# A change to a kernel

A Trainium2 kernel in raw Bass. Each change is traced through the code before it is run; then its result is given, and at the end why.

## The inputs

The reference program's inputs, by name, type and shape:

~~~text
x: float32 [2, 512, 128]
ctx_1024: float32 [2, 77, 128]
g_xattn: float32 [4]
g_ffn: float32 [4]
L0_xattn_Wq: float32 [128, 128]
L0_xattn_Wk: float32 [128, 128]
L0_xattn_Wv: float32 [128, 128]
L0_xattn_Wp: float32 [128, 128]
L0_xattn_focusing_factor: float32 []
L0_ffn_norm_weight: float32 [128]
L0_ffn_router_weight: float32 [16, 128]
L0_ffn_router_bias: float32 [16]
L0_ffn_fc1_weight: float32 [16, 512, 128]
L0_ffn_fc1_bias: float32 [16, 512]
L0_ffn_fc2_weight: float32 [16, 128, 512]
L0_ffn_fc2_bias: float32 [16, 128]
L1_xattn_Wq: float32 [128, 128]
L1_xattn_Wk: float32 [128, 128]
L1_xattn_Wv: float32 [128, 128]
L1_xattn_Wo: float32 [128, 128]
L1_xattn_pre_g: float32 [128]
L1_xattn_pre_b: float32 [128]
L1_xattn_ln_g: float32 [128]
L1_xattn_ln_b: float32 [128]
L1_ffn_Wq: float32 [128, 128]
L1_ffn_bq: float32 [128]
L1_ffn_Wk: float32 [128, 128]
L1_ffn_bk: float32 [128]
L1_ffn_Wv: float32 [128, 128]
L1_ffn_bv: float32 [128]
L1_ffn_Wo: float32 [128, 128]
L1_ffn_bo: float32 [128]
L1_ffn_Wg: float32 [128, 8]
L1_ffn_bg: float32 [8]
L1_ffn_W1: float32 [8, 128, 512]
L1_ffn_b1: float32 [8, 512]
L1_ffn_W2: float32 [8, 512, 128]
L1_ffn_b2: float32 [8, 128]
L1_ffn_g1: float32 [128]
L1_ffn_be1: float32 [128]
L1_ffn_g2: float32 [128]
L1_ffn_be2: float32 [128]
L2_xattn_W_q: float32 [128, 128]
L2_xattn_W_k: float32 [128, 128]
L2_xattn_W_v: float32 [128, 128]
L2_xattn_W_o: float32 [128, 128]
L2_xattn_b_o: float32 [128]
L2_ffn_router_w: float32 [128, 9]
L2_ffn_router_b: float32 [9]
L2_ffn_w1: float32 [8, 128, 512]
L2_ffn_w2: float32 [8, 512, 128]
L3_xattn_ln_gamma: float32 [128]
L3_xattn_ln_beta: float32 [128]
L3_xattn_w_q: float32 [128, 1024]
L3_xattn_w_kv: float32 [128, 2048]
L3_xattn_w_out: float32 [1024, 128]
L3_xattn_b_out: float32 [128]
L3_xattn_gate: float32 [1]
L3_ffn_w_router: float32 [128, 8]
L3_ffn_w1: float32 [8, 128, 512]
L3_ffn_b1: float32 [8, 512]
L3_ffn_w2: float32 [8, 512, 128]
L3_ffn_b2: float32 [8, 128]
~~~

## The kernel

This version passes the check below. Parts that the changes do not touch are left out, as marked.

~~~python
from contextlib import ExitStack
import numpy as np
import concourse.bass as bass
from concourse import mybir
F32 = mybir.dt.float32
BF16 = mybir.dt.bfloat16
U32 = mybir.dt.uint32
ALU = mybir.AluOpType
ACT = mybir.ActivationFunctionType
AX = mybir.AxisListType
P = 128
D = 128
B = 2
N = 512
T = B * N
NT = T // P
HT = NT // B
C = 77
F = 512
FC = F // P
SLOTS = 64
E0 = 16
E = 8
PAIRS = E0 // 2
KEEP = 5
EPS = 1e-5
RING = 6
UB = 5
UW = UB * P
UK = 8 * C
CROSS_KEPT = 12000
UNITS0, QUERIES0, VW0 = {1: 0, 2: NT, 3: 3 * NT}, {1: 0, 2: B, 3: 2 * B}, {1: 0, 2: B, 3: 3 * B}
UPW = 2 * F + FC
BLOCKS = 15
ALL = B * BLOCKS
LATER = BLOCKS - E
LAST = 5
ROWS = BLOCKS * P + N
NEG = -3.0e38
W_PARTS = [("ctxT", B * C), ("L0_WqT", D), ("L0_WkT", D), ("L0_WvT", D), ("L0_WpT", D), ("L0_routerT", 32), ("router_b", 1),
           ("L1x_Wq", D), ("L1x_Wk", D), ("L1x_Wv", D), ("L1x_Wo", D),
           ("L1f_Wq", D), ("L1f_WqR", D), ("L1f_Wk", D), ("L1f_WkR", D), ("L1f_Wv", D), ("L1f_Wo", D),
           ("L1f_Wg", E), ("L2x_WqT", D), ("L2x_Wk", D), ("L2x_Wv", D), ("L2x_Wo", D), ("L2f_router", E + 1),
           ("L3x_wqT", 1024), ("L3x_wk", 1024), ("L3x_wv", 1024), ("L3x_wout", 1024), ("L3f_router", E),
           ("pre_g", 1), ("pre_b", 1), ("L3_gamma", 1), ("L3_beta", 1),
           ("norm_col", 1), ("bq", 1), ("bqR", 1), ("bk", 1), ("bkR", 1)]
R_PARTS = [("g_xattn", 4), ("g_ffn", 4), ("gate", 1), ("focus", 1), ("ln_g", D), ("ln_b", D),
           ("bv", D), ("bo", D), ("g1", D), ("be1", D), ("g2", D), ("be2", D), ("bg", E),
           ("L2_bo", D), ("L2_router_b", E + 1), ("b_out", D)]
C_PARTS = [("ident", P), ("mask16", 16), ("mask8", 8), ("mask2", 2), ("blocks", D), ("order8", 8), ("order9", 9),
           ("own16", 16), ("cos", N), ("sin", N), ("iota", SLOTS // 2), ("pairsel", PAIRS * P), ("earlier", P), ("same", P),
           ("tri", P // 2), ("ones16", P // 2), ("base8", E), ("over8", E), ("later", 7), ("spare", HT), ("last_id", LAST), ("count128", P), ("fills", 3)]
def columns(parts):
    at, out = 0, {}
    for name, n in parts:
        out[name] = (at, n)
        at += n
    return out, at
W_AT, W_COLS = columns(W_PARTS)
W_FIRST = W_AT["L1x_Wq"][0]
R_AT, R_COLS = columns(R_PARTS)
R_FIRST = R_AT["ln_g"][0]
C_AT, C_COLS = columns(C_PARTS)
C_FIRST = C_AT["cos"][0]
def shape_constants():
    c = np.zeros((P, C_COLS), np.float32)
    def put(name, a):
        at, n = C_AT[name]
        c[0:a.shape[0], at:at + n] = a
# ... lines 70 to 84 left out
    sel = np.zeros((E0, PAIRS, P))
    for pair in range(PAIRS):
        for m in range(P):
            sel[2 * pair + m // SLOTS, pair, m] = 1
# ... lines 89 to 91 left out
    put("pairsel", sel.reshape(E0, PAIRS * P))
# ... lines 93 to 96 left out
    slots = np.tile(1 + np.arange(SLOTS, dtype=np.float32), (P, 1)).view(np.uint32) >> 16
# ... lines 98 to 107 left out
def build(nc, wpack, rpack, cpack, ones_in, ctx_rows, x_in, up0, up, b_l0, b2_l1, b2_l3, scratch, rows, out):
    with ExitStack() as ctx:
        def sb(name, shape, dt=F32):
            return ctx.enter_context(nc.sbuf_tensor(name, shape, dt))
        sems = {}
        def sem(name):
            if name not in sems:
                sems[name] = ctx.enter_context(nc.semaphore(name))
            return sems[name]
        Wt = sb("Wt", [P, W_COLS])
        Rt = sb("Rt", [P, R_COLS])
        Ct = sb("Ct", [P, C_COLS])
        CX = sb("CX", [C, B, D])
        B0 = sb("B0", [E0, D])
        B2 = sb("B2", [E, 2, D])
        RINGW = sb("RINGW", [P, RING, UPW])
# ... lines 124 to 154 left out
        BIG = sb("BIG", [P, 22528])
        PS = ctx.enter_context(nc.psum_tensor("PS", [P, 8, 512], F32))
        def w(name, a=0, b=None):
            at, n = W_AT[name]
            return Wt[:, at + a:at + (n if b is None else b)]
        def r(name, rows=P):
            at, n = R_AT[name]
            return Rt[0:rows, at:at + n]
        def c(name, rows=P):
            at, n = C_AT[name]
            return Ct[0:rows, at:at + n]
        ident = c("ident")
        big_at = [0]
        def big(rows, cols, dt=F32):
            n = cols if dt == F32 else (cols + 1) // 2
            a = BIG[0:rows, big_at[0]:big_at[0] + n]
            big_at[0] += n
            assert big_at[0] <= 22528, big_at[0]
            return a if dt == F32 else a.bitcast(dt)
        big_at[0] = 0
        KF = big(C, B * D).rearrange("p (b d) -> p b d", b=B)
        FW = B * D + B * N
        FALL = [big(P, FW) for _ in range(2)]
        FPARTS = ((C, 0, B * D), (P, B * D, B * D + N), (P, B * D + N, FW))
        FT = [[a[0:rows, lo:hi] for a in FALL] for rows, lo, hi in FPARTS]
        FR = [big(P, FW, BF16).rearrange("p (a f) -> p a f", f=D) for _ in range(4)]
        VA = big(C, B * (D + 2)).rearrange("p (b d) -> p b d", b=B)
        KVM = big(P, B * (D + 16)).rearrange("p (b d) -> p b d", b=B)
        QF = big(P, T).rearrange("p (t d) -> p t d", t=NT)
        QT = big(P, T)
        big_at[0] = 0
        LG, LW, ONESR = (big(P, T // 4) for _ in range(3))
        OVER, EVEN, OVERC, EVENC = (big(P, T // 4) for _ in range(4))
        TOP = big(P, SLOTS)
        TOPS = big(E0, 4 * SLOTS)
        M8 = big(E0, 8)
        BOUND, TOTALS = big(P, 1), big(P, 2)
        S0 = big(P, NT * T, BF16).rearrange("p (t s) -> p t s", t=NT)
        S0T = big(P, PAIRS * T, BF16).rearrange("p (q t) -> p q t", q=PAIRS)
        XP = big(P, NT * 3 * D, BF16).rearrange("p (t i d) -> p t i d", t=NT, i=3)
        WP = big(P, NT * 48, BF16).rearrange("p (t i e) -> p t i e", t=NT, i=3)
        XET = YT
# ... lines 197 to 202 stand in the diff
            vt = [big(P, B * units * UW).rearrange("p (b u w) -> p b u w", b=B, u=units) for _ in range(2 if k == 3 else 1)]
            raw = [big(P, chunks * B * C).rearrange("p (c b k) -> p c b k", c=chunks, b=B) for _ in range(2)]
            end = big_at[0]
            if k > 1:
                big_at[0] = CROSS_KEPT
            kt = big(P, B * heads * C).rearrange("p (b h k) -> p b h k", b=B, h=heads)
            vw = big(P, B * units * UW).rearrange("p (b u i d) -> p b u i d", b=B, u=units, i=UB)
            if k == 1:
                big_at[0] = 0
            sc = [big(P, UW) for _ in range(4)]
            pt = [big(P, UW) for _ in range(3)]
            x = dict(vt=vt, raw=raw, kt=kt, vw=vw, sc=sc, pt=pt)
            if k > 1:
                assert end <= CROSS_KEPT
# ... lines 217 to 222 stand in the diff
        QS = big(75, 16 * T, BF16).rearrange("p (h t) -> p h t", h=16)
        KS = big(75, 16 * T, BF16).rearrange("p (h t) -> p h t", h=16)
        VS = big(P, NT * 16 * 32).rearrange("p (t h d) -> p t h d", t=NT, h=16)
        flat_acc = ACC[:, :, :].rearrange("p t d -> p (t d)")
        PIE = [RINGW[:, j, 0:512].bitcast(BF16) for j in range(6)]
        PR = [a[:, n * N:(n + 1) * N] for a in (YT[:, :], flat_acc) for n in (0, 1)] + [big(P, N) for _ in range(4)]
        TURNED = [RG[:, :], RK[:, :]]
        flat_y = Y[:, :, :].rearrange("p t d -> p (t d)")
        PARTS = [[RG[:, :], flat_y[:, 0:N], flat_y[:, N:2 * N]], [RK[:, :], YT[:, 0:N], YT[:, N:2 * N]]]
        JUNK = [TMP[:, :], flat_y[:, 0:N], flat_y[:, N:2 * N]]
        def high(a):
            return a.bitcast(BF16).rearrange("p (n i) -> p n i", i=2)[:, :, 1]
        def big_from(at, rows, cols):
            big_at[0] = at
            return big(rows, cols)
        big_at[0] = 1024
        XT = [big(P, FC * P) for _ in range(2)]
        HBLK = [big(P, FC * P).rearrange("p (c s) -> p c s", c=FC) for _ in range(2)]
        YS = [YT[:, n * D:(n + 1) * D] for n in range(4)]
        XS1 = big_from(7000, P, BLOCKS * D).rearrange("p (n d) -> p n d", n=BLOCKS)
        XS2 = big_from(21504, P, LATER * D).rearrange("p (n d) -> p n d", n=LATER)
        PLACED = [ACC[:, 0:HT, :], ACC[:, HT:NT, :], Y[:, 0:HT, :], YT[:, N:2 * N].rearrange("p (e r) -> p e r", e=HT)]
        SGR = big_from(12000, P, 4 * N)
# ... lines 246 to 249 left out
        YG = {kb: big_from(at, P, HT * 2 * D).rearrange("p (t i d) -> p t i d", t=HT, i=2) for kb, at in YG_AT.items()}
        def rows_in(k, lo, hi):
            if k == 1:
                return XS1[:, lo:hi, :]
            return Y[:, lo:hi, :] if hi <= E else XS2[:, lo - E:hi - E, :]
# ... lines 255 to 279 left out
        FS = sb("FS", [P, 3, 12])
        MPB = sb("MPB", [P, HT, 3, 4], BF16)
        def bc(ap, n, axis):
            a = ap.unsqueeze(axis)
            shape = list(a.shape)
            shape[axis] = n
            return a.to_broadcast(shape)
# ... lines 287 to 290 left out
        ROUTE = [Route(b) for b in range(B)]
# ... lines 292 to 294 left out
            return range(4 * (g % 4), min(4 * (g % 4) + 4, BLOCKS))
        def routed(k):
            return E + 1 if k == 2 else E
        def route(k, b):
            return B * (k - 1) + b
        ROUTER = {1: "L1f_Wg", 2: "L2f_router", 3: "L3f_router"}
        GATED = {1: 0, 3: B}
        TURN_AT, LOGITS_AT, RANK_AT = {1: 1, 2: 0, 3: 0}, {1: 3, 2: 1, 3: 1}, {1: 6, 2: 4, 3: 4}
        COMB_AT = {1: (8, 12), 3: (15, 19)}
        PREPARE_AT, SCORED_AT = {1: (9,), 2: (4, 6, 8)}, {1: (14, 16, 18), 2: (10, 12, 14)}
        VW_AT, NEXT_AT = {1: (19, 21, 23, 25), 2: (16, 18, 20, 22)}, {1: 27, 2: 25}
        RETURN_AT, ROWS_AT = {1: (20, 22, 24, 25), 2: (21, 23, 24), 3: (23,)}, {1: 11, 2: 15, 3: 15}
        LATER_TURN = {1: 2, 4: 12, 5: 17}
        SPLIT_AT, SHARES_AT = 9, 14
        OWN_NORMS = 4
        SCORED0 = {2: 0, 3: 3}
        NORM_OF = {(2, 1): 16, (2, 0): 17, (3, 1): 20, (3, 0): 21}
        APPLY_STEP, BIAS_STEP = {2: 6, 3: 6}, 10
        def turn_at(k, g):
            if k > 1 and g in LATER_TURN:
                return LATER_TURN[g]
            first = BLOCKS * (g // 4) + group_of(g).start
            before = BLOCKS * ((g - 1) // 4) + group_of(g - 1).start
            return max(before, first - 4) + (k == 1 and g == 4)
# ... lines 319 to 333 stand in the diff
        QK_BANKS = ((0, 2), (6, 0))
        LAST_MAX = [(5, 3), (5, 4), (5, 5), (5, 6), (5, 7), (6, 0), (6, 1), (6, 2)]
        AHEAD = 4
        def MAX_AHEAD(g, p):
            if g == 0:
                units = range(AHEAD + 2 * p, AHEAD + 2 * p + 2) if p < 4 else range(AHEAD + 4 + p, AHEAD + 5 + p)
                return [(1 + i // 8, i % 8) for i in units]
            if (g, p) in LAST_MAX:
                return [(7, LAST_MAX.index((g, p)))]
            return [(g + 2, p)] if g < 5 else []
        HOOK_AT = {1: 0, 2: 3, 3: 3}
        TURN_STEP = {1: 2, 2: 7, 3: 7}
        QUERY_STEP = 3
        HALF_STEP = 13
        class Steps:
            def __init__(self, eng, s):
                self.eng, self.s, self.n, self.told = eng, s, 0, {}
            def do(self, ins):
                ins.then_inc(self.s, 1)
                self.n += 1
                self.eng.wait_ge(self.s, self.n)
            def settle(self, name):
                self.told[name] = self.told.get(name, 0) + 1
                self.eng.wait_ge(sem(name), self.told[name])
            def counted(self, name, n):
                self.told[name] += n
            def mark(self, ins):
                ins.then_inc(self.s, 1)
                self.n += 1
                return self.n
            def until(self, count):
                self.eng.wait_ge(self.s, count)
        FOCUS_AT = {"ln": 0, "sum": 3, "exp": 6, "scaled": 9}
        L0_AT = {"kv": 0, "q": 1, "sums": 3, "y": 5, "o": 7, "logits": 9}
        block = ctx.enter_context(nc.Block())
# ... lines 369 to 390 stand in the diff
            def spill(b, which):
                blocks = scratch[which].rearrange("(i j p) t -> i j p t", i=3, j=3)
                for n in range(3):
                    if b == 0:
                        sp.wait_ge(sem("packed"), 3 * which + n + 1)
                    to = blocks[:, n] if which == 0 else blocks[n]
                    src = PIE[3 * which + n][:, cols(b)].unsqueeze(1).to_broadcast([P, 3, N])
                    sp.dma_start(to[:, :, cols(b)].rearrange("r p t -> p r t"), src).then_inc(sem(f"spilled{b}_{which}"), 16)
            def stack(b, which, heads, signal):
                rows = scratch[which].rearrange("(r h) t -> r h t", h=16)
                for lo, hi in ((0, 64), (64, 72)):
                    sp.dma_start((QS, KS)[which][lo:hi, heads, cols(b)], rows[lo:hi, heads, cols(b)]).then_inc(sem(signal), 16)
            first, rest, every = slice(0, 4), slice(4, 16), slice(0, 16)
            sp.wait_ge(sem("scattered"), 2)
            sp.dma_start(KS[72:75, :, :].rearrange("p h t -> p (h t)").bitcast(F32), ones_in).then_inc(sem("ones_stacked"), 16)
            for which in range(2):
                spill(0, which)
            for which in range(2):
                sp.wait_ge(sem(f"spilled0_{which}"), 16 * 3)
                stack(0, which, first, "stacked_first")
            for which in range(2):
                stack(0, which, rest, "stacked_rest")
            for which in range(2):
                sp.wait_ge(sem("late_pieces"), which + 1)
                spill(1, which)
            for g in range(8):
                sp.wait_ge(sem("max_rows"), g + 1)
                b, h0 = g // 4, 4 * (g % 4)
                sp.dma_start(QS[72:75, h0:h0 + 4, cols(b)], MT[g % 2]).then_inc(sem(f"max_stacked{g % 2}"), 16)
                if g == 0:
                    for which in range(2):
                        sp.wait_ge(sem(f"spilled1_{which}"), 16 * 3)
                        stack(1, which, every, "stacked_second")
            def load_block(n):
                k, b, i = n // ALL + 1, n % ALL // BLOCKS, n % BLOCKS
                if i < E:
                    src = up[E * (k - 1) + i]
                else:
                    if i == E:
                        sp.wait_ge(sem("experts_known"), route(k, b) + 1)
                    chosen = ROUTE[b].expert_int[0:1, i - E:i - E + 1]
                    src = up[sp.value_load(chosen, min_val=0, max_val=E - 1) + E * (k - 1)]
                if n >= RING:
# ... lines 434 to 440 stand in the diff
                if k == 1:
                    sp.wait_ge(sem("scores"), P)
                if b:
                    sp.wait_ge(sem("rows_turned"), 8 * (k - 1) + 4)
                for n, (lo, hi) in enumerate(((0, 4), (4, 8), (8, BLOCKS))):
                    if k > 1 and n == 0:
                        continue
                    src = rows[b][lo * P:hi * P, :].rearrange("(n p) d -> p n d", p=P)
                    sp.dma_start(rows_in(k, lo, hi), src).then_inc(sem(f"rows_loaded{b}_{n}"), 16)
            for n in range(RING):
                load_block(n)
            for k in (1, 2, 3):
                load_rows(k, 0)
                for i in range(ALL):
                    n = ALL * (k - 1) + i
                    if i == ROWS_AT[k]:
                        load_rows(k, 1)
                    if k == 3 and i == SPLIT_AT + 1:
                        sp.wait_ge(sem("slots_sent"), 1)
                        sp.dma_start(rows[1][BLOCKS * P:BLOCKS * P + 16, :].rearrange("r (p n) -> (r p) n", n=16), ROUTE[1].sent)\
                            .then_inc(sem("slots_stored"), 16)
                    if k == 3 and i == SPLIT_AT + 3:
                        sp.wait_ge(sem("slots_stored"), 16)
                        every = rows[1][BLOCKS * P:BLOCKS * P + 16, :].rearrange("(o r) p -> o (r p)", o=1)
                        sp.dma_start(SGR, every.to_broadcast([P, 4 * N])).then_inc(sem("slots_spread"), 16)
                    if n >= 3 * ALL - LAST:
                        continue
# ... lines 468 to 470 left out
                    if i + RING < ALL:
                        load_block(n + RING)
                if k < 3:
                    sp.wait_ge(sem("returned1"), 16 * HT * k)
                    sp.wait_ge(sem("returned1_late"), 16 * HT * k)
                    for n in range(ALL * k, ALL * k + RING):
# ... lines 477 to 482 left out
        def _(pool):
# ... lines 484 to 519 left out
            def cross_setup(k, heads, chunks):
                x = CROSS[k]
                for ch in range(chunks):
                    hs = slice(2 * ch, 2 * ch + 2) if chunks > 1 else slice(0, heads)
                    n = hs.stop - hs.start
                    mask = c({2: "mask2", 8: "mask8", 16: "mask16"}[n])
                    pool.wait_ge(sem("x_kv_raw"), (k - 1) + ch // 3 + 1)
                    for b in range(B):
                        if k < 3:
                            nc.gpsimd.tensor_tensor(x["kt"][:, b, hs, :], bc(x["raw"][0][:, ch, b, :], n, 1), bc(mask, C, 2), ALU.mult)
                        units = [(hs.start // 8, hs)] if n == 2 else [(u, slice(8 * u, 8 * u + 8)) for u in range(heads // 8)]
                        for u, part in units:
                            m = part.stop - part.start
                            at = (part.start - 8 * u) * C
                            dst = x["vt"][ch % len(x["vt"])][:, b, u, at:at + m * C].rearrange("p (h k) -> p h k", h=m)
                            ins = nc.gpsimd.tensor_tensor(dst, bc(x["raw"][1][:, ch, b, :], m, 1),
                                                          bc(mask[:, part.start - hs.start:part.stop - hs.start], C, 2), ALU.mult)
                ins.then_inc(sem("x_kv_masked"), 1)
            def cross_units(k, heads):
# ... lines 539 to 541 left out
                for u in range(NT * heads // 8):
# ... lines 543 to 546 left out
                    if k > 1 and u < OWN_NORMS:
                        continue
# ... lines 549 to 555 left out
            def pads(k):
                for n, s in enumerate(CROSS[k]["sc"]):
                    ins = nc.gpsimd.memset(s[:, UK:UW], 0.0)
                ins.then_inc(sem("pads_ready"), 1)
            def dispatch(k, b, t):
                for i in range(2):
                    at = bass.IndirectOffsetOnAxis(ap=ROUTE[b].slot_int[:, i, t:t + 1], axis=0)
                    nc.gpsimd.indirect_dma_start(rows[b], at, XH[:, HT * b + t, :], None).then_inc(sem(f"dispatched{b}"), 16)
# ... lines 564 to 579 left out
            def bring(k, b):
# ... lines 581 to 584 left out
                for n in range(2 * HT):
                    t, i = n // 2, n % 2
                    at = bass.IndirectOffsetOnAxis(ap=slots[:, i, t:t + 1], axis=0)
                    landed = sem("returned1_late" if b and t >= HT // 2 else f"returned{b}")
                    nc.gpsimd.indirect_dma_start(YG[k, b][:, t, i, :], None, rows[b], at).then_inc(landed, 16)
# ... lines 590 to 649 left out
        def _(act):
# ... lines 651 to 653 left out
            at = R_AT["g_xattn"][0]
            nc.scalar.activation(TG[:, :], Rt[:, at:at + 9], ACT.Tanh).then_inc(sem("tg_ready"), 1)
            nc.scalar.activation(OT[:, 0:1], c("order8")[:, 0:1], ACT.Ln)
            turns = [0]
            def transposed(b, dst, scale=None, bias=None, bank=None):
# ... lines 659 to 663 left out
                else:
                    ins = nc.scalar.activation(dst[:, cols(b)], src, ACT.Identity, bias=bias, scale=scale)
                ins.then_inc(sem("tr_ready"), 1)
            def cross_raw(k, r, chunks):
                x = CROSS[k]
                lo, hi = 3 * r, min(3 * r + 3, chunks)
                act.wait_ge(sem("x_kv_done"), (k - 1) + r + 1)
                for i in range(2):
                    src = PS[:, 6 + i, 0:(hi - lo) * B * C].rearrange("p (c b k) -> p c b k", c=hi - lo, b=B)
                    ins = nc.scalar.activation(x["raw"][i][:, lo:hi, :, :], src, ACT.Copy)
                ins.then_inc(sem("x_kv_raw"), 1)
            def cross_scored(k, r, scale):
# ... lines 676 to 678 left out
                for i in range(2):
                    if k == 2:
                        lo, hi = 462 * (2 * r + i), min(462 * (2 * r + i) + 462, B * 16 * C)
                        ins = nc.scalar.activation(kt[:, lo:hi], PS[:, 6 + i, 0:hi - lo], ACT.Copy, scale=scale)
                        continue
                    lo, n = 3 * r, min(3, 8 - 3 * r)
                    src = PS[:, 6 + i, 0:n * B * C].rearrange("p (h b k) -> p h b k", h=n, b=B)
                    turned_keys = x["kt"].rearrange("p b (h i) k -> p i h b k", i=2)
                    ins = nc.scalar.activation(turned_keys[:, i, lo:lo + n, :, :], src, ACT.Copy, scale=scale)
# ... lines 688 to 695 left out
            def cross_tiles(k, heads, chunks, scale, turn_in):
# ... lines 697 to 701 left out
                def apply(b):
                    act.wait_ge(sem("ln_rstd"), NORM_OF[k, b])
                    for t in range(HT * b, HT * b + HT):
                        ins = nc.scalar.activation(XH[:, t, :], X[:, t, :], ACT.Identity, bias=SHIFT[:, t:t + 1], scale=RS[:, t, 0:1])
# ... lines 706 to 709 left out
                for s in range(units + 3):
                    if s < units:
# ... lines 712 to 716 left out
                        for h in range(4, 8):
                            e = a[:, h * C:(h + 1) * C]
                            raw = e if k == 1 else PS[:, 2 * (s % 2) + 1, (h - 4) * C:(h - 3) * C]
                            ins = nc.scalar.activation(e, raw, ACT.Exp, bias=NTOP[:, s % 2, h:h + 1],
                                                       accum_out=REC[:, s % 4, h:h + 1])
                        ins.then_inc(sem("x_s_exp"), 1)
                    if s >= 3:
# ... lines 724 to 726 left out
                        for n, (lo, hi) in enumerate(((0, 3), (3, 5))):
                            act.wait_ge(sem("x_p_turned"), 2 * UNITS0[k] + 2 * u + n + 1)
                            nc.scalar.activation(x["pt"][u % 3][:, lo * P:hi * P], PS[:, 4 + n, 0:(hi - lo) * P], ACT.Copy)\
# ... lines 730 to 746 left out
            def focus_ln(fi, rows, groups):
                t1, t2 = FT[fi]
                act.wait_ge(sem("focus_abs"), fi + 1)
                st.do(nc.scalar.activation(t1, t2, ACT.Ln, bias=SM[0:rows, 63:64]))
                nc.scalar.activation(t1, t1, ACT.Identity, scale=r("focus", rows)).then_inc(sem("focus_done"), 1)
            def focus_exp(fi, rows, groups):
# ... lines 753 to 755 left out
                for g in range(groups):
                    ins = nc.scalar.activation(t2[:, g * D:(g + 1) * D], t1[:, g * D:(g + 1) * D], ACT.Exp,
                                               bias=FS[0:rows, fi, 4 + g:5 + g], accum_out=FS[0:rows, fi, 8 + g:9 + g])
# ... lines 759 to 791 left out
            for b in range(B):
                act.wait_ge(sem("l0_products"), L0_AT["logits"] + b + 1)
                quads = slice(64 * b, 64 * b + 64)
                nc.scalar.activation(LG[quads, :], PS[quads, b, 0:T // 4], ACT.Identity, bias=w("router_b")[quads, :])\
                    .then_inc(sem("l0_logits_ready"), 1)
            def router_exp(k, n):
                act.wait_ge(sem("router_shifted"), k + 1)
                nc.scalar.activation(GM[:, :, 0:n], GL[:, :, 0:n], ACT.Exp).then_inc(sem("router_exp"), 1)
            act.wait_ge(sem("ctx_turned"), 1)
            nc.scalar.activation(CTXN[:, :], PS[:, 5, 0:B * C], ACT.Identity, bias=w("pre_b"), scale=w("pre_g"))\
                .then_inc(sem("ctxn_ready"), 1)
            router_exp(0, E0)
            cross_raw(1, 0, 1)
            for n in range(2):
                act.wait_ge(sem("gathered"), n + 1)
                nc.scalar.activation(XET[:, cols(n)], PS[:, 4 + n, :], ACT.Identity, scale=w("norm_col")).then_inc(sem("gathered_ready"), 1)
            def slots_out(q):
                act.wait_ge(sem("slots_turned"), q + 1)
                nc.scalar.activation(S0T[:, q, :], PS[:, 4 + q % 2, :].bitcast(BF16), ACT.Copy)\
                    .then_inc(sem("slots_turned_ready"), 1)
            for q in range(PAIRS):
                act.wait_ge(sem("l0_hidden"), q + 1)
                if q >= 2:
                    act.wait_ge(sem("expert_used"), 2 * q - 2)
# ... lines 816 to 822 stand in the diff
                if q:
                    slots_out(q - 1)
                if 0 <= q - VALUES_AT - 1 < B:
                    cross_vw(1, q - VALUES_AT - 1, 1)
            slots_out(PAIRS - 1)
            def blocks(k, func):
                base = ALL * (k - 1)
                def rows_out(g):
                    act.wait_ge(sem("rows_turned"), 8 * (k - 1) + g + 1)
                    w = len(group_of(g)) * P
                    nc.scalar.activation(XT[g % 2][:, 0:w], PS[:, 0, 0:w], ACT.Copy).then_inc(sem("rows_turned_ready"), 1)
                def placed_out(b):
                    act.wait_ge(sem("half_placed"), placed(k, b) + 1)
                    nc.scalar.activation(XT[0][:, 0:2 * P], PS[:, 0, 0:2 * P], ACT.Copy).then_inc(sem("half_ready"), 1)
                    act.wait_ge(sem("rows_turned"), 8 * (k - 1) + 4 * b + 1)
                    nc.scalar.activation(XT[0][:, 2 * P:4 * P], PS[:, 5, 0:2 * P], ACT.Copy).then_inc(sem("rows_turned_ready"), 1)
                if k > 1:
                    placed_out(0)
                else:
                    rows_out(0)
                for n in range(ALL):
                    act.wait_ge(sem("block_hidden"), base + n + 1)
                    if k == 2:
                        ins = nc.scalar.activation(HBLK[n % 2].rearrange("p c s -> p (c s)"), PS[:, 1 + n % 2, :], func)
                    else:
                        for ch in range(FC):
                            ins = nc.scalar.activation(HBLK[n % 2][:, ch, :], PS[:, 1 + n % 2, ch * P:(ch + 1) * P], func,
                                                       bias=RINGW[:, ring_slot(base + n), 2 * F + ch:2 * F + ch + 1])
# ... lines 851 to 921 left out
        def _(dve):
# ... lines 923 to 925 left out
            dve.wait_ge(sem("x_loaded"), 16)
# ... lines 927 to 952 left out
            def count_larger(val, n, order, between=None):
                R, S, even, odd = FR
                blocks_of, heads = val.shape[1] // D, D // n
# ... lines 956 to 993 left out
            for b in range(B):
                st.do(v.bn_stats(ST6[0:C, b, :], CX[:, b, :]))
# ... lines 996 to 999 left out
            for b in range(B):
                ins = v.tensor_scalar(CTXH[:, b, :], CX[:, b, :], SM[0:C, 32 + 2 * b:33 + 2 * b],
# ... lines 1002 to 1022 left out
            def keep(fi, dst):
                rows, lo, hi = FPARTS[fi]
                kept = FR[0][0:rows, lo // D:hi // D, :]
# ... lines 1026 to 1091 left out
            for n in range(SLOTS // 8):
                top = TOP[:, 8 * n:8 * n + 8]
                st.do(v.max(top, src))
                if n < SLOTS // 8 - 1:
                    st.do(v.match_replace(LW, top, src, NEG))
                src = LW
            for q in range(4):
                ins = v.tensor_copy(TOPS.rearrange("e (n q i) -> e q n i", q=4, i=8)[:, q],
                                    TOP[32 * q:32 * q + E0, :].rearrange("e (n i) -> e n i", i=8))
            ins.then_inc(sem("lists_ready"), 1)
            st.settle("lists_ready")
            for n in range(SLOTS // 8):
                heads = TOPS[:, 0:32 * (n + 1)]
                st.do(v.max(M8[:, :], heads))
                if n < SLOTS // 8 - 1:
                    st.do(v.match_replace(heads, M8[:, :], heads, NEG))
            for q in range(4):
                ins = v.tensor_copy(BOUND[32 * q:32 * q + E0, :], M8[:, 7:8])
# ... lines 1110 to 1120 left out
            v.scalar_tensor_tensor(out=LW, in0=EVEN, scalar=SLOTS + 0.5, in1=EVEN, op0=ALU.is_lt, op1=ALU.mult)\
# ... lines 1122 to 1124 left out
            places = PS[:, 3, 0:2 * P].rearrange("p (h q e) -> p q h e", h=2, q=4)[:, :, :, 0:E0]
            twice = TMP2[:, 0:NT * E0].bitcast(BF16).rearrange("p (t e j) -> p t e j", t=NT, j=2)
# ... lines 1127 to 1130 left out
            for t in range(NT):
                slots = c("iota").bitcast(BF16).rearrange("p (s j) -> p s j", j=2)
                v.tensor_tensor(S0[:, t, :].rearrange("p (e s j) -> p e s j", e=E0, j=2), bc(slots, E0, 1),
                                bc(twice[:, t], SLOTS // 2, 2), ALU.is_equal).then_inc(sem("slots_ready"), 1)
                st.settle("slots_ready")
            dve.wait_ge(sem("l0_logits_turned"), 1)
            router(0, E0, PS[:, 2, 0:2 * P].rearrange("p (h q e) -> p q h e", h=2, q=4)[:, :, :, 0:E0])
# ... lines 1138 to 1141 left out
            st.do(v.tensor_tensor(GS[:, :, :], GS[:, :, :], bc(G2[:, :], E0, 2), ALU.mult))
# ... lines 1143 to 1146 left out
            own = c("mask2").unsqueeze(1).unsqueeze(1).to_broadcast([P, PAIRS, 3, 2])
# ... lines 1148 to 1150 left out
            for q in range(PAIRS):
                dve.wait_ge(sem("expert_used"), 2 * q + 2)
# ... lines 1153 to 1164 left out
            def attended_bias(k, b):
                bias = r({2: "L2_bo", 3: "b_out"}[k])
                st.do(v.tensor_tensor(X[:, half(b), :], X[:, half(b), :], bc(bias, HT, 1), ALU.add))
            def cross_tiles(k, heads, tail, before):
# ... lines 1169 to 1171 left out
                for s in range(units + 6):
# ... lines 1173 to 1176 left out
                    if k > 1 and s == HALF_STEP:
                        ln_stats(0, X, True)
                        assert norms[0] == NORM_OF[k, 0]
# ... lines 1180 to 1366 left out
            def blocks(k, after):
                base = ALL * (k - 1)
                for i in range(ALL):
                    n = base + i
# ... lines 1371 to 1417 left out
            for b in range(B):
                dve.wait_ge(sem("qk_done"), 2 * b + 1)
                for which in range(2):
# ... lines 1421 to 1427 left out
                    if b:
# ... lines 1429 to 1431 left out
                        continue
# ... lines 1433 to 1502 left out
            def out_add(b):
# ... lines 1504 to 1514 left out
                assert not shift or norms[0] == NORM_OF[2, 1]
# ... lines 1516 to 1523 left out
            def level2_out(b):
# ... lines 1525 to 1527 left out
                assert b == 0 or norms[0] == NORM_OF[3, 1]
# ... lines 1529 to 1549 left out
        def _(pe):
# ... lines 1551 to 1566 left out
            def cross_kv(k, r, chunks, wk, wv, keys):
                lo, hi = 3 * r, min(3 * r + 3, chunks)
                if r:
                    pe.wait_ge(sem("x_kv_raw"), (k - 1) + r)
                for ch in range(lo, hi):
                    at = (ch - lo) * B * C
                    mm(PS[:, 6, at:at + B * C], wk[:, ch * D:(ch + 1) * D], keys, start=True, stop=True)
                    ins = mm(PS[:, 7, at:at + B * C], wv[:, ch * D:(ch + 1) * D], w("ctxT"), start=True, stop=True)
                ins.then_inc(sem("x_kv_done"), 1)
            def cross_scored(k, r, wq):
# ... lines 1577 to 1580 left out
                    pe.wait_ge(sem("x_kv_raw"), (k - 1) + (1 if k < 3 else 3))
# ... lines 1582 to 1584 left out
                for i in range(2):
                    if k == 2:
                        lo, hi = 462 * (2 * r + i), min(462 * (2 * r + i) + 462, B * 16 * C)
                        ins = mm(PS[:, 6 + i, 0:hi - lo], wq, kt[:, lo:hi], start=True, stop=True)
                        continue
                    rows = slice(64 * i, 64 * i + 64)
                    for ch in range(3 * r, min(3 * r + 3, 8)):
                        at = (ch - 3 * r) * B * C
                        ins = mm(PS[:, 6 + i, at:at + B * C], wq[rows, ch * D:(ch + 1) * D],
                                 x["raw"][0][rows, ch, :, :].rearrange("p b k -> p (b k)"), start=True, stop=True)
                ins.then_inc(sem("x_scored_done"), 1)
            def cross_vw(k, n, units, wo):
# ... lines 1597 to 1602 left out
                    pe.wait_ge(sem("x_kv_raw"), (k - 1) + (1 if k < 3 else 3))
                else:
                    pe.wait_ge(sem("x_vw_ready"), VW0[k] + n)
                for i in range(UB):
                    out_i = PS[:, 6, i * D:(i + 1) * D] if i < 3 else PS[:, 7, (i - 3) * D:(i - 2) * D]
                    if k < 3:
                        ins = mm(out_i, x["vt"][0][:, b, u, i * P:(i + 1) * P], wo, start=True, stop=True)
                        continue
                    pairs = sorted({min(i * P // (2 * C), 3), min((i * P + P - 1) // (2 * C), 3)})
                    for pair in pairs:
                        ch = 4 * u + pair
                        ins = mm(out_i, x["vt"][ch % 2][:, b, u, i * P:(i + 1) * P], wo[:, ch * D:(ch + 1) * D],
# ... lines 1615 to 1692 left out
            def half_ranks(k, b):
                pe.wait_ge(sem("picked"), route(k, b) + 1)
                both = ROUTE[b].both
                for t in range(HT + 1):
                    at = PS[:, route_bank(k, b), 64 + t * E:64 + (t + 1) * E]
                    for t2 in range(min(t + 1, HT)):
                        ins = mm(at, TRI if t2 == t else ONES16, both[:, t2, :], start=(t2 == 0), stop=(t2 == min(t, HT - 1)))
                ins.then_inc(sem("ranked"), 1)
            def blocks(k, m, norms, next_m=None, next_norm=None):
                base = ALL * (k - 1)
                def rows_turn(g):
                    b, at = g // 4, group_of(g)
                    if at.start in (0, 4, 8):
                        pe.wait_ge(sem(f"rows_loaded{b}_{at.start // 4}"), 16 * k)
                    if g:
                        pe.wait_ge(sem("rows_turned_ready"), 8 * (k - 1) + g)
                    for n, i in enumerate(at):
                        ins = tp(PS[:, 0, n * P:(n + 1) * P], rows_in(k, i, i + 1)[:, 0, :], ident)
                    ins.then_inc(sem("rows_turned"), 1)
                def direct_rows(b):
                    if b:
                        pe.wait_ge(sem("rows_turned_ready"), 8 * (k - 1) + 4 * b)
                    for half in range(2):
                        for t in range(HT):
                            pe.wait_ge(sem("rows_placed"), HT * placed(k, b) + t + 1)
                            places = PLACED[t][:, 2 * half:2 * half + 2, :].rearrange("p e r -> p (e r)")
                            ins = mm(PS[:, (0, 5)[half], 0:2 * P], XH[:, HT * b + t, :], places, start=(t == 0), stop=(t == HT - 1))
                        ins.then_inc(sem(("half_placed", "rows_turned")[half]), 1)
# ... lines 1721 to 1727 stand in the diff
                        pe.wait_ge(sem("rows_turned_ready"), 8 * (k - 1) + g + 1)
                    if base + n >= 2:
                        pe.wait_ge(sem("block_gelu"), base + n - 1)
                    for ch in range(FC):
                        ins = mm(PS[:, 1 + n % 2, ch * P:(ch + 1) * P], RINGW[:, ring_slot(base + n), ch * P:(ch + 1) * P],
                                 XT[g % 2][:, (i % 4) * P:(i % 4 + 1) * P], start=True, stop=True)
                    ins.then_inc(sem("block_hidden"), 1)
                def second(n):
                    pe.wait_ge(sem("block_gelu"), base + n + 1)
                    if base + n >= 2:
                        pe.wait_ge(sem("block_copied"), base + n - 1)
                    for ch in range(FC):
                        ins = mm(PS[:, 3 + n % 2, 0:D], HBLK[n % 2][:, ch, :],
                                 RINGW[:, ring_slot(base + n), F + ch * D:F + (ch + 1) * D], start=(ch == 0), stop=(ch == FC - 1))
                    ins.then_inc(sem("block_out"), 1)
                def add_last(n):
                    j = n - (ALL - LAST)
                    pe.wait_ge(sem("last_placed"), j + 1)
                    pe.wait_ge(sem("block_copied"), base + n + 1)
                    for t in range(HT):
                        ins = mm(PS[:, 7, t * D:(t + 1) * D], SL[:, j, t * P:(t + 1) * P], YS[(base + n) % 4],
                                 start=(j == 0 and t == 0), stop=(j == LAST - 1 and t == HT - 1))
                    ins.then_inc(sem("last_added"), 1)
# ... lines 1751 to 1858 left out
            mm(PS[:, 3, 509:510], c("same"), TOTALS[:, 0:1], start=False, stop=True).then_inc(sem("totals_summed"), 1)
            keep_busy(0, 3)
            pe.wait_ge(sem("places_ready"), 1)
            for h in range(2):
                ins = tp(PS[:, 3, h * P:(h + 1) * P], LW[:, h * P:(h + 1) * P], ident)
            ins.then_inc(sem("places_turned"), 1)
            keep_busy(0, 1)
            pe.wait_ge(sem("xp_ready"), 1)
            for t in range(NT):
                pe.wait_ge(sem("slots_ready"), t + 1)
                for n in range(2):
                    for i in range(3):
                        ins = mm(PS[:, 4 + n, :], XP[:, t, i, :], S0[:, t, cols(n)], start=(t == 0 and i == 0),
                                 stop=(t == NT - 1 and i == 2))
                    if t == NT - 1:
                        ins.then_inc(sem("gathered"), 1)
            pe.wait_ge(sem("idb_ready"), 1)
            pe.wait_ge(sem("gathered_ready"), 2)
            def slots_turn(q):
                if q >= 2:
                    pe.wait_ge(sem("slots_turned_ready"), q - 1)
                for t in range(NT):
                    ins = tp(PS[:, 4 + q % 2, :].bitcast(BF16)[:, t * P:(t + 1) * P], S0[:, t, q * P:(q + 1) * P], IDB[:, :])
                ins.then_inc(sem("slots_turned"), 1)
# ... lines 1883 to 1892 stand in the diff
                y = 3 - q % 2
                pe.wait_ge(sem("l0_hidden_ready"), q + 1)
                if q >= 2:
                    pe.wait_ge(sem("yp_ready"), q - 1)
                sel = c("pairsel", E0)[:, q * P:(q + 1) * P]
                mm(PS[:, y, 0:D], sel, B0[:, 0:D], start=True, stop=False)
                for ch in range(FC):
# ... lines 1900 to 1906 stand in the diff
                pe.wait_ge(sem("x_kv_raw"), 1)
                for q in range(PAIRS):
                    for t in range(NT):
                        ins = mm(PS[:, 7, 6 * q:6 * q + 6], S0[:, t, q * P:(q + 1) * P], WP[:, t, :, 2 * q:2 * q + 2],
                                 start=(t == 0), stop=(t == NT - 1))
                ins.then_inc(sem("shares_gathered"), 1)
            hidden0(0)
            for q in range(PAIRS):
                if q + 1 < PAIRS:
                    if q >= 1:
                        pe.wait_ge(sem("l0_hidden_ready"), q)
                    hidden0(q + 1)
                slots_turn(q)
                second0(q)
                if q == 1:
                    gather_shares()
                if 0 <= q - VALUES_AT < B:
                    cross_vw(1, q - VALUES_AT, 1, ident)
            pe.wait_ge(sem("slots_turned_ready"), PAIRS)
            for b in range(B):
                for q in range(PAIRS):
                    pe.wait_ge(sem("yp_ready"), q + 1)
                    for j in range(HT):
                        t = HT * b + j
# ... lines 1931 to 1941 left out
            for b in range(B):
                turn(6, b, XH, "xh_ready", 6 + b + 1)
                turned(6, b)
                for which, names in enumerate((("L1f_Wq", "L1f_WqR"), ("L1f_Wk", "L1f_WkR"))):
                    if b and which:
                        pe.wait_ge(sem("parted"), 1)
                    for n, name in enumerate(names):
# ... lines 1949 to 2065 left out
def kernel(**inputs):
# ... lines 2067 to 2071 left out
    def chunked(m):
        return m.reshape(-1, P, m.shape[1]).transpose(1, 0, 2).reshape(P, -1)
# ... lines 2074 to 2099 left out
    def experts(w1, w2, b1):
        n = w1.shape[0]
        second = w2.reshape(n, FC, P, D).transpose(0, 2, 1, 3).reshape(n, P, FC * D)
        return np.concatenate([w1, second, b1.reshape(n, FC, P).transpose(0, 2, 1)], 2)
    arrays = {
        "wpack": np.concatenate([parts[n] for n, _ in W_PARTS], 1),
        "rpack": np.concatenate([rows[n] for n, _ in R_PARTS])[None],
        "cpack": shape_constants(),
        "ones": np.full((3, 16 * T // 2), 0x3F803F80, np.uint32).view(np.float32),
        "ctx_rows": a["ctx_1024"].transpose(1, 0, 2),
        "x": a["x"].reshape(NT, P, D).transpose(1, 0, 2),
        "up0": experts(a["L0_ffn_fc1_weight"].transpose(0, 2, 1), a["L0_ffn_fc2_weight"].transpose(0, 2, 1),
                       a["L0_ffn_fc1_bias"]),
        "up": np.concatenate([experts(a["L1_ffn_W1"], a["L1_ffn_W2"], a["L1_ffn_b1"]),
                              experts(a["L2_ffn_w1"], a["L2_ffn_w2"], np.zeros((E, F), np.float32)),
# ... lines 2115 to 2120 left out
    t = {n: nc.dram_tensor(n, x.shape, F32, kind="ExternalInput").ap() for n, x in arrays.items()}
    out = nc.dram_tensor("out", (P, NT, D), F32, kind="ExternalOutput").ap()
    scratch = nc.dram_tensor("scratch", (2, 72 * 16, T), BF16).ap()
    rows = [nc.dram_tensor(f"rows{b}", (ROWS, D), F32).ap() for b in range(B)]
    build(nc, t["wpack"], t["rpack"], t["cpack"], t["ones"], t["ctx_rows"], t["x"], t["up0"], t["up"], t["b_l0"],
# ... lines 2126 to 2128 left out
~~~

## The check

Each version is built for the chip and then run in the instruction-level simulator with its race detector on. The run must end, and the outputs must be finite and agree with the reference within bounds. A version can fail by a data race, a semaphore race, a deadlock, NaN or inf, wrong values, a read of memory that it has not written, or a refusal by the build. The simulator fills memory that was never written with NaN and refuses most reads of bytes that still belong to an earlier tile.

## Change 1, to the kernel above

~~~diff
--- before.py
+++ after.py
@@ -197,6 +197,8 @@
         GSL = big(P, PAIRS)
         HST = [XH[:, n * HT:n * HT + HT, :] for n in range(B)]
         YP = big(P, PAIRS * 3 * D, BF16).rearrange("p (q i d) -> p q i d", q=PAIRS, i=3)
+        l0_end = big_at[0]
+        assert l0_end + 2 * UPW <= 16592
         def cross_buffers(at, tiles_at, k, heads, chunks):
             units = heads // 8
             big_at[0] = at
@@ -217,6 +219,10 @@
             else:
                 x["qc"] = big(P, T).rearrange("p (b n) -> p b n", b=B)
             return x
+        EARLY0 = {n: BIG[:, at:at + UPW] for n, at in zip(range(RING, 2 * RING), [l0_end + j * UPW for j in range(2)]
+                                                         + [BIG.shape[1] - j * UPW for j in range(1, 5)])}
+        def expert0(n):
+            return EARLY0[n] if n in EARLY0 else RINGW[:, n % RING, :]
         CROSS = {1: cross_buffers(16592, 0, 1, 8, 1), 2: cross_buffers(FC * N * 2, 0, 2, 16, 1),
                  3: cross_buffers(FC * N * 2, 0, 3, 16, 8)}
         big_at[0] = 0
@@ -319,15 +325,19 @@
         def placed(k, b):
             return B * (k - 2) + b
         def ring_slot(n):
-            return (E0 + n) % RING
+            return (E0 - RING + n) % RING
+        def expert0_ready(eng, n):
+            if n in EARLY0:
+                eng.wait_ge(sem(f"early_loaded{(n - RING) // 3}"), 16 * 3)
+            else:
+                expert_ready(eng, n if n < RING else n - RING)
         def tiles(bank):
             return PS[:, bank, :].rearrange("p (t d) -> p t d", t=HT)
         def expert_ready(eng, n):
             eng.wait_ge(sem(f"expert_loaded{n % RING}"), 16 * (n // RING + 1))
         def inputs_ready(eng):
-            for name in ("x_loaded", "consts_loaded", "weights_loaded"):
-                eng.wait_ge(sem(name), 16)
-            eng.wait_ge(sem("rows_loaded"), 16 * 2)
+            eng.wait_ge(sem("x_loaded"), 16)
+            eng.wait_ge(sem("inputs_loaded"), 16 * 4)
         def rest_ready(eng):
             eng.wait_ge(sem("rest_loaded"), 16 * 6)
         VALUES_AT = 4
@@ -369,22 +379,23 @@
         @block.sync
         def _(sp):
             sp.dma_start(X[:, :, :], x_in).then_inc(sem("x_loaded"), 16)
-            sp.dma_start(Ct[:, 0:C_FIRST], cpack[:, 0:C_FIRST]).then_inc(sem("consts_loaded"), 16)
-            sp.dma_start(Wt[:, 0:W_FIRST], wpack[:, 0:W_FIRST]).then_inc(sem("weights_loaded"), 16)
-            sp.dma_start(CX[:, :, :], ctx_rows).then_inc(sem("rows_loaded"), 16)
-            sp.dma_start(Rt[:, 0:R_FIRST], rpack[:, 0:R_FIRST].to_broadcast([P, R_FIRST])).then_inc(sem("rows_loaded"), 16)
+            sp.dma_start(Ct[:, 0:C_FIRST], cpack[:, 0:C_FIRST]).then_inc(sem("inputs_loaded"), 16)
+            sp.dma_start(Wt[:, 0:W_FIRST], wpack[:, 0:W_FIRST]).then_inc(sem("inputs_loaded"), 16)
+            sp.dma_start(CX[:, :, :], ctx_rows).then_inc(sem("inputs_loaded"), 16)
+            sp.dma_start(Rt[:, 0:R_FIRST], rpack[:, 0:R_FIRST].to_broadcast([P, R_FIRST])).then_inc(sem("inputs_loaded"), 16)
             sp.dma_start(B0[:, :], b_l0).then_inc(sem("rest_loaded"), 16)
             sp.dma_start(B2[:, 0, :], b2_l1).then_inc(sem("rest_loaded"), 16)
             sp.dma_start(B2[:, 1, :], b2_l3).then_inc(sem("rest_loaded"), 16)
             sp.dma_start(Ct[:, C_FIRST:], cpack[:, C_FIRST:]).then_inc(sem("rest_loaded"), 16)
             sp.dma_start(Rt[:, R_FIRST:], rpack[:, R_FIRST:].to_broadcast([P, R_COLS - R_FIRST])).then_inc(sem("rest_loaded"), 16)
             sp.dma_start(Wt[:, W_FIRST:], wpack[:, W_FIRST:]).then_inc(sem("rest_loaded"), 16)
-            def load_experts(lo, hi):
-                for n in range(lo, hi):
-                    if n >= RING:
-                        sp.wait_ge(sem("expert_used"), n - RING + 1)
-                    sp.dma_start(RINGW[:, n % RING, :], up0[n] if n < E0 else up[n - E0]).then_inc(sem(f"expert_loaded{n % RING}"), 16)
-            load_experts(0, E0)
+            for n in range(E0):
+                if n in EARLY0:
+                    sp.dma_start(expert0(n), up0[n]).then_inc(sem(f"early_loaded{(n - RING) // 3}"), 16)
+                    continue
+                if n >= RING:
+                    sp.wait_ge(sem("expert_used"), n - 2 * RING + 1)
+                sp.dma_start(expert0(n), up0[n]).then_inc(sem(f"expert_loaded{n % RING}"), 16)
             for b in range(B):
                 fill = up0.rearrange("e p n -> (e p) n")[0:ROWS * D // (2 * F), 0:2 * F]
                 sp.dma_start(rows[b].rearrange("(r a) d -> r (a d)", a=2 * F // D), fill).then_inc(sem("rows_filled"), 16)
@@ -434,7 +445,7 @@
                     sp.wait_ge(sem("block_out"), n - RING + 1)
                 else:
                     sp.wait_ge(sem("expert_used"), E0)
-                r = E0 + n
+                r = E0 - RING + n
                 sp.dma_start(RINGW[:, r % RING, :], src).then_inc(sem(f"expert_loaded{r % RING}"), 16)
             def load_rows(k, b):
                 sp.wait_ge(sem(f"dispatched{b}"), 16 * 2 * HT * k)
@@ -816,7 +827,7 @@
                 for j in range(2):
                     for ch in range(FC):
                         at = ch * P + j * SLOTS
-                        bias = RINGW[:, (2 * q + j) % RING, 2 * F + ch:2 * F + ch + 1]
+                        bias = expert0(2 * q + j)[:, 2 * F + ch:2 * F + ch + 1]
                         ins = nc.scalar.activation(HST[q % 2][:, ch, j * SLOTS:(j + 1) * SLOTS],
                                                    PS[:, q % 2, at:at + SLOTS], ACT.Gelu, bias=bias)
                 ins.then_inc(sem("l0_hidden_ready"), 1)
@@ -1721,7 +1732,7 @@
                 def first(n):
                     b, i = n // BLOCKS, n % BLOCKS
                     g = 4 * b + i // 4
-                    expert_ready(pe, E0 + base + n)
+                    expert_ready(pe, E0 - RING + base + n)
                     if k > 1 and i < 2:
                         pe.wait_ge(sem("half_ready"), placed(k, b) + 1)
                     else:
@@ -1883,10 +1894,10 @@
             def hidden0(q):
                 for j in range(2):
                     n = 2 * q + j
-                    expert_ready(pe, n)
+                    expert0_ready(pe, n)
                     for ch in range(FC):
                         at = ch * P + j * SLOTS
-                        ins = mm(PS[:, q % 2, at:at + SLOTS], RINGW[:, n % RING, ch * P:(ch + 1) * P],
+                        ins = mm(PS[:, q % 2, at:at + SLOTS], expert0(n)[:, ch * P:(ch + 1) * P],
                                  XET[:, n * SLOTS:(n + 1) * SLOTS], start=True, stop=True)
                 ins.then_inc(sem("l0_hidden"), 1)
             def second0(q):
@@ -1900,7 +1911,7 @@
                     for j in range(2):
                         n = 2 * q + j
                         ins = mm(PS[64 * j:64 * j + 64, y, 0:D], HST[q % 2][:, ch, j * SLOTS:(j + 1) * SLOTS],
-                                 RINGW[:, n % RING, F + ch * D:F + (ch + 1) * D], start=False, stop=(ch == FC - 1))
+                                 expert0(n)[:, F + ch * D:F + (ch + 1) * D], start=False, stop=(ch == FC - 1))
                 ins.then_inc(sem("expert_used"), 2)
             def gather_shares():
                 pe.wait_ge(sem("shares_ready"), 1)
~~~

### Trace

1. Hunks in the diff's order.
   - Buffers: `l0_end` and an assertion against 16592; `EARLY0` maps experts 6..11 to views of `BIG`; `expert0(n)` picks `EARLY0` or `RINGW`.
   - Ring arithmetic: `ring_slot` becomes `(E0 - RING + n) % RING`. `expert0_ready` waits on `early_loaded0/1` or `expert_loaded`.
   - `inputs_ready`: four loads share `inputs_loaded`, waited at 64.
   - Sync queue: input loads renamed; the expert loop sends 6..11 to `BIG` without a wait and 12..15 to the ring.
   - `load_block`: `r = E0 - RING + n`.
   - ACT bias, `hidden0` and `second0` use the new names; PE `first` takes the index `E0 - RING + base + n`.

2. Shared input semaphore. The sync queue issues `Ct`, `Wt`, `CX` and `Rt`, each adding 16 to `inputs_loaded`. The total is 64, and `inputs_ready` waits for `16 * 4`. Could a partial sum meet the wait? Only all four loads reach 64, so no. The Trainium skill's page on DMA warns about intermediate counts, and this wait uses the full sum. Users of the old names in left-out lines cannot be checked.

3. Early semaphores. `(n - RING) // 3` gives 0 for n = 6, 7, 8 and 1 for n = 9, 10, 11. Each semaphore receives 48 and is waited at 48. Expert 6 waits for all of 6..8, which is conservative. No false pass.

4. Ring use in level 0.
   - n = 0..5 fill slots 0..5, count 16 each.
   - n = 12 goes to slot 0 after `expert_used >= 1`, in practice 2 from pair 0. n = 13 waits for 2; n = 14 and 15 wait for 3 and 4, met by pair 1's 4. Slots 0..3 held experts 0..3, so each reuse is ordered.
   - The reader calls `expert_ready(eng, 6)` for n = 12: slot 0, value 16 * 2. For n = 15: index 9, slot 3, value 32. These match.

5. Ring use after level 0. Block n = 0 has r = 10, slot 4, and the consumer waits `expert_loaded4 >= 16 * (10 // 6 + 1) = 32`. Slot 4 had only expert 4 before, so 32 is its second load. n = 2 has r = 12, slot 0, value 48, after experts 0 and 12. n = 89 has r = 99, slot 3, value 16 * 17; by the uniform numbering it is the seventeenth use. `load_block` for the first ring waits `expert_used >= 16`, so experts 4 and 5 are finished. The renumbering closes.

6. `l0_end`, in fp32 columns. Seven areas of 256 give 1792; `TOP` 1856; `TOPS` 2112; `M8` 2120; `BOUND` and `TOTALS` 2123; `S0` 4096 gives 6219; `S0T` 4096 gives 10315; `XP` 1536 gives 11851; `WP` 192 gives 12043; `GSL` 8 gives 12051; `YP` 1536 gives 13587. `UPW` = 2 * 512 + 4 = 1028, so experts 6 and 7 lie at 13587..15643. The assertion holds against 16592.
   The focus buffers before them: 256 + 2560 + 2560 + 260 + 288 + 1024 + 1024 = 7972. Experts 6 and 7 do not meet them.

7. The four upper views. `BIG.shape[1]` is 22528.
   - Expert 8: 21500..22528.
   - Expert 9: 20472..21500.
   - Expert 10: 19444..20472.
   - Expert 11: 18416..19444.
   All are within `BIG` and mutually disjoint.

8. What else lives there? `CROSS[1]` is `cross_buffers(16592, 0, 1, 8, 1)` with `units` = 1.
   - `vt`: 2 * 640 = 1280, at 16592..17872.
   - `raw`: two of 154, to 18180, which is `end`.
   - `if k > 1: big_at[0] = CROSS_KEPT` does not apply at k = 1, so `kt` continues at 18180.
   - `kt`: 2 * 8 * 77 = 1232, at 18180..19412.
   - `vw`: 1280, at 19412..20692.
   Only after `vw` does `if k == 1: big_at[0] = 0` move the tiles down. So `kt` overlaps expert 11 in 18416..19412, and `vw` overlaps experts 11, 10 and 9.

9. Question: is `kt` written only after expert 11 has been read? Pool writes it in `cross_setup(1)` after `x_kv_raw >= 1`: `nc.gpsimd.tensor_tensor(x["kt"][:, b, hs, :], ...)`, followed by `vt` for the same b, for b = 0 then b = 1; then `x_kv_masked` is raised. ACT's `cross_raw(1, 0, 1)` raises `x_kv_raw` before its expert loop begins. The call to `cross_setup` is in left-out lines, so its place is bounded by consumers. PE's `cross_vw(1, 0, 1, ident)` reads `x["vt"][0]` at q = `VALUES_AT` = 4, after `hidden0(5)` and `second0(4)`. Hence `vt`, and `kt` before it on Pool, must be written before PE reaches `second0(5)`.

10. `second0(5)` reads `expert0(11)[:, 512:1024]`, columns 18928..19440. `kt` for b = 1 is 18796..19412. The common range 18928..19412 is read as fc2 weights after the masked keys must already have been produced. A Pool wait for `expert_used >= 12` before setup would deadlock against the consumer at q = 4. So no placement can order `kt` after all of expert 11's reads.

11. The DMA side. Expert 11 is issued on the sync queue with no wait on Pool or on `kt`. The first printed wait on `early_loaded1` is for expert 9 in `hidden0(4)`. `x_kv_raw` = 1 comes before that loop, so by the printed wait Pool may write `kt` while the expert 11 transfer is unfinished. The expert loop holds only `expert_used` waits for the ring slots, and the printed Pool function waits only on `x_kv_raw`. That is an unordered write against write.

12. The `vw` overlap. At q = 4 PE makes the value products for b = 0; ACT's `cross_vw(1, 0, 1)` runs in its q = 5 pass, after raising `l0_hidden_ready` 6. Its destination is `vw` b = 0, columns 19412..20052. PE's `second0(5)` waits only `l0_hidden_ready >= 6` (and `yp_ready`), then reads expert 10's second half at 19956..20468. The common range is 19956..20052. ACT's copy follows the increment PE needs, so PE's reads and ACT's write can overlap. The body of the ACT helper is left out, but the order of calls gives no closing line.

13. Hardware form. The new operands are fp32 SBUF views for DMA, PE and an ACT bias, all starting at partition 0, and PSUM banks are unchanged. The capacity assertions still pass, so a refusal by the build is not indicated. The sync loop waits on no work that depends on itself.

14. Weighing. The semaphore renumbering is consistent. The fault is storage: experts 9..11 share columns with live `kt` and `vw`. If Pool happened to be ordered between the loads and their use, the values would be wrong; the printed waits instead leave the DMA write against Pool's `kt`, and ACT's `vw` write against PE's weight reads, unordered. The race detector is expected to report that first, ahead of any output comparison.

Verdict before the run: it fails with a data race (chance of passing: 4 in 100).

### Result

The version failed with a data race.

~~~text
RaceCondition: Single-core race (core 0)
WRITE(BIG) without proper synchronization with prior op WRITE(BIG) that updates early_loaded1 to 48, but this WRITE only waited on early_loaded1 >= 0. The prior op is SDMA packets on HWDGE queue of SP (qSPDynamicHW) engines 0,1,2,3,4,5,6,7,8,9,10,11,12,13,14,15 (#22 on engine 0).
Prior Instruction I-74 :  SP DMACopy out=[dt.float32@BIG_set+18416:[[22528, 128], [1, 1028]]] in=[dt.float32@up0_set+1447424:[[1028, 128], [1, 1028]]] queue=qSPDynamicHW mode=Copy oob_is_err=True cce_op=AluOpType.bypass single_packet=False ant_dge_precooked=True  update:S[early_loaded1]+=16
Current Instruction I-1174 :  PL TensorTensor wait:S[x_kv_raw]>=1 out=[dt.float32@BIG_set+18180:[[22528, 128], [1, 616]]] in=[dt.float32@BIG_set+17872:[[22528, 128], [0, 8], [1, 77]], dt.float32@Ct_set+144:[[2942, 128], [1, 8], [0, 77]]] op=AluOpType.mult 
~~~

## Why change 1 failed

Another version passed the same check. Against the failing version (the hunks that bear on the fault; 4 others are left out):

~~~diff
--- before.py
+++ after.py
@@ -24,7 +24,8 @@
 PAIRS = E0 // 2
 KEEP = 5
 EPS = 1e-5
-RING = 6
+RING = 7
+EARLY = 3
 UB = 5
 UW = UB * P
 UK = 8 * C
@@ -219,10 +220,11 @@
             else:
                 x["qc"] = big(P, T).rearrange("p (b n) -> p b n", b=B)
             return x
-        EARLY0 = {n: BIG[:, at:at + UPW] for n, at in zip(range(RING, 2 * RING), [l0_end + j * UPW for j in range(2)]
-                                                         + [BIG.shape[1] - j * UPW for j in range(1, 5)])}
+        EARLY0 = {RING + j: BIG[:, at:at + UPW] for j, at in enumerate((l0_end, l0_end + UPW, BIG.shape[1] - UPW))}
         def expert0(n):
-            return EARLY0[n] if n in EARLY0 else RINGW[:, n % RING, :]
+            if n in EARLY0:
+                return EARLY0[n]
+            return RINGW[:, (n if n < RING else n - EARLY) % RING, :]
         CROSS = {1: cross_buffers(16592, 0, 1, 8, 1), 2: cross_buffers(FC * N * 2, 0, 2, 16, 1),
                  3: cross_buffers(FC * N * 2, 0, 3, 16, 8)}
         big_at[0] = 0
~~~

The added `EARLY0` list counts down from the end of `BIG` and puts expert 11 at 18416..19444. `cross_buffers(16592, 0, 1, 8, 1)` had already laid `kt` at 18180..19412 and `vw` at 19412..20692; the layout drops to 0 only after `vw`.

I-74 is the expert 11 load, the third to raise `early_loaded1`, hence 48. I-1174 is Pool's masked-key write for b = 0, 616 columns from 18180. They share 18416..18796. Pool waits for `x_kv_raw` >= 1, raised without anyone having waited on that load, so nothing orders the two writes. In the kernel before the change, level-0 experts lived only in `RINGW`.

The repair's `enumerate((l0_end, l0_end + UPW, BIG.shape[1] - UPW))` keeps three early experts, 7, 8 and 9, at 13587..14615, 14615..15643 and 21500..22528, all clear of 16592..20692. With `RING = 7`, `expert0` sends experts 10 and 11 to ring slots 0 and 1. The overlap itself is gone, so this is a cure.

The rule comes from the message: a sync-queue DMA's write and an engine's later write to the same place need an ordering wait. The Trainium skill's DMA page says data has landed only at the full semaphore count. A chip would likely be harmed (not run): even if the load lands first, the keys replace expert 11's weights before PE uses them.

The trace in hindsight. The forecast was right. Step 11 decided it, on the overlap from step 8: the expert 11 load against Pool's `kt` write, the pair in the message. The result settles that Pool's wait on `x_kv_raw` is not ordered after the load.

Step 9 placed `cross_setup` through its consumers because its call is left out, and it took the wait for `vt` in PE's `cross_vw` as given. Step 12 rested on the left-out body of ACT's `cross_vw`; the message does not test it. That second overlap, `vw` with experts 9 to 11, is absent from the passing version: expert 9 starts at 21500, above 20692, and experts 10 and 11 are in the ring.

To carry over. When a prefetch is moved into spare columns of a shared buffer, list every area of that buffer live during the prefetch's life, including areas laid out before a cursor reset such as `kt` and `vw` here, and compare their column ranges. An assertion on one side of the free space does not cover areas counted down from the other end.
